# Two-layer cross-attention and feed-forward stack with residuals over batch pairs

A Trainium2 kernel in raw Bass, and a series of changes to it. Each change is traced through the code, then its result is given.

The kernel keeps all of X in SBUF, split into NG groups of two batch rows, and updates each group in place. A first loop runs three chains one group apart: chain A (first attention) on group i, chain B (first feed-forward) on i - 1 and chain C (second attention) on i - 2. A second loop runs chains D and E, the feed-forward with ternary weights, its hidden normalisation and the final residual, before SP stores each group. TensorE writes eight fixed PSUM banks, ScalarE evacuates and applies activations, VectorE does statistics, softmax reductions and residuals, and GpSimd computes rstd, context copies and bias sums. Nothing is scheduled automatically: every hand-over is a hand-placed semaphore, and in the loops its count grows with the group index.

## The inputs

The reference program's inputs, by name, type and shape:

~~~text
x: float32 [16, 256, 128]
ctx_1024: float32 [16, 64, 128]
L0_xattn_w_sim: float32 [384]
L0_xattn_b_sim: float32 [1]
L0_xattn_W_qv: float32 [512, 128]
L0_xattn_b_qv: float32 [128]
L0_ffn_Win: float32 [128, 64]
L0_ffn_bin_: float32 [64]
L0_ffn_W1: float32 [64, 16]
L0_ffn_b1: float32 [64, 16]
L0_ffn_W2: float32 [64, 16]
L0_ffn_b2: float32 [64]
L0_ffn_Wout: float32 [64, 128]
L0_ffn_bout: float32 [128]
L1_xattn_WQ: float32 [128, 128]
L1_xattn_WK: float32 [128, 128]
L1_xattn_WV: float32 [128, 128]
L1_ffn_W_fc: float32 [512, 128]
L1_ffn_ln_w: float32 [512]
L1_ffn_ln_b: float32 [512]
L1_ffn_W_proj: float32 [128, 512]
~~~

## The kernel

This version passes the check below.

~~~python
from contextlib import ExitStack
import concourse.bass as bass
from concourse import mybir
P = 128
GT = 4
EPS = 1e-5
ABSMEAN_EPS = 1e-6
ALU = mybir.AluOpType
ACT = mybir.ActivationFunctionType
F32 = mybir.dt.float32
F16 = mybir.dt.float16
AX_X = mybir.AxisListType.X
def xattn_ffn_stack(nc, x, ctx, w_sim, b_sim, W_qv, b_qv, Win, bin_, W1, b1, W2, b2, Wout, bout,
                    WQ, WK, WV, W_fc, ln_w, ln_b, W_proj, out):
    NB, S, D = x.shape
    SK = ctx.shape[1]
    NG = NB // 2
    M, INNER = W1.shape
    HID = W_fc.shape[0]
    HC = HID // P
    assert D == P and S == 2 * P and SK == 64 and M == 64 and HC == 4
    GC = GT * P
    SCALE = float(D) ** -0.5
    RELU_PE = 8
    RING = 4
    with ExitStack() as es:
        def sb(name, shape, dt=F32):
            return es.enter_context(nc.sbuf_tensor(name, shape, dt))
        def sem(name):
            return es.enter_context(nc.semaphore(name))
        bank = [es.enter_context(nc.psum_tensor(f"bank{i}", [P, 512], F32)) for i in range(8)]
        X = sb("X", [P, NG * GC])
        CTX = sb("CTX", [P, NG * P])
        ident = sb("ident", [P, P])
        ones = sb("ones", [P, P])
        neg_half = sb("neg_half", [P, GT])
        eps = sb("eps", [P, GT])
        rows = sb("rows", [13, P])
        cols = sb("cols", [P, 13])
        w1_sim, w2_sim, w3_sim = cols[:, 0:1], cols[:, 1:2], cols[:, 2:3]
        lnw_col = [cols[:, 3 + c:4 + c] for c in range(HC)]
        lnb_col = [cols[:, 7 + c:8 + c] for c in range(HC)]
        b2_col, bin_col = cols[:, 11:12], cols[:, 12:13]
        w1_in = sb("w1_in", [P, INNER])
        b1_in = sb("b1_in", [P, INNER])
        w2_in = sb("w2_in", [P, INNER])
        wqv = sb("wqv", [P, 4, P])
        keys_bias = sb("keys_bias", [P, 2, P])
        bsim = sb("bsim", [P, 1])
        win = sb("win", [P, M])
        wout = sb("wout", [P, P])
        bout_rep = sb("bout_rep", [P, P])
        wq, wk, wv = sb("wq", [P, P]), sb("wk", [P, P]), sb("wv", [P, P])
        wfc = sb("wfc", [P, HC, P])
        wpj = sb("wpj", [P, HC, P])
        w2_rep = sb("w2_rep", [P, P])
        wkq = sb("wkq", [P, P])
        wvT = sb("wvT", [P, P])
        diag = sb("diag", [P, RELU_PE, P])
        absum = sb("absum", [P, 2])
        gamma = sb("gamma", [P, 2])
        inv_gamma = sb("inv_gamma", [P, 2])
        above = sb("above", [P, 2, HID])
        below = sb("below", [P, 2, HID])
        wfcT = sb("wfcT", [P, HID], F16)
        wpjT = sb("wpjT", [P, HC, P])
        wpjT_ln = sb("wpjT_ln", [P, HC, P])
        lnb_rep = sb("lnb_rep", [P, HC, P])
        out_bias = sb("out_bias", [P, P])
        def norm_set(c):
            return {"stats": sb(f"stats{c}", [P, GT, 6]), "mv": sb(f"mv{c}", [P, GT, 2]),
                    "ve": sb(f"ve{c}", [P, GT]), "rstd": sb(f"rstd{c}", [P, GT]),
                    "xn": sb(f"xn{c}", [P, GC])}
        nA, nB, nC, nD = norm_set("A"), norm_set("B"), norm_set("C"), norm_set("D")
        xTA, xTB, xTC = sb("xTA", [P, GC]), sb("xTB", [P, GC]), sb("xTC", [P, GC])
        ctxA, ctxC = sb("ctxA", [P, P]), sb("ctxC", [P, P])
        cTA, cTC = sb("cTA", [P, P]), sb("cTC", [P, P])
        simkey = sb("simkey", [P, P])
        keysA = sb("keysA", [P, 2, P])
        keysC = sb("keysC", [P, 2, P])
        simA = sb("simA", [P, 2, P])
        mxA, mxC = sb("mxA", [P, 4]), sb("mxC", [P, 4])
        shA, shC = sb("shA", [P, 2, P]), sb("shC", [P, 2, P])
        pA, pC = sb("pA", [P, 2, P]), sb("pC", [P, 2, P])
        smA, smC = sb("smA", [P, 4]), sb("smC", [P, 4])
        rsA, rsC = sb("rsA", [P, 4]), sb("rsC", [P, 4])
        aA, aC = sb("aA", [P, 2, P]), sb("aC", [P, 2, P])
        aTA, aTC = sb("aTA", [P, 2, P]), sb("aTC", [P, 2, P])
        m4 = sb("m4", [4, 1])
        m4d = sb("m4d", [4, 4])
        gmax = sb("gmax", [P, 2])
        msh = sb("msh", [P, 4])
        eb = sb("eb", [P, 4])
        esum = sb("esum", [P, 2])
        erec = sb("erec", [P, 2])
        hc = sb("hc", [P, 2])
        w14 = sb("w14", [P, 2, P])
        prodT = sb("prodT", [P, GC])
        sB = sb("sB", [P, 2 * P])
        uP = sb("uP", [P, RING, 2 * P])
        uV = sb("uV", [P, RING, 2 * P])
        accB = sb("accB", [P, 2 * P])
        gT = sb("gT", [P, 2 * P])
        xb = sb("xb", [P, GC])
        hiD = sb("hiD", [P, GC], F16)
        loD = sb("loD", [P, GC], F16)
        gel = sb("gel", [P, GT, HID])
        statsE = sb("statsE", [P, GT, 6])
        mvE = sb("mvE", [P, GT, 2])
        veE = sb("veE", [P, GT])
        rsE = sb("rsE", [P, GT])
        gn = sb("gn", [P, GT, HID])
        gnT = sb("gnT", [P, GT, HID])
        xe = sb("xe", [P, GC])
        ld_x = sem("ld_x")
        ld_ctx, ld_rows, ld_inner, ld_qv, ld_keys, ld_in, ld_out, ld_proj, ld_ffn = (
            sem(n) for n in ("ld_ctx", "ld_rows", "ld_inner", "ld_qv", "ld_keys", "ld_in", "ld_out",
                             "ld_proj", "ld_ffn"))
        stored = sem("stored")
        (s_ones, s_id0, s_ident, s_rowsT, s_cols, s_w2rep, s_bias, s_diag, s_wkq_mm, s_wkq, s_wvT_mm,
         s_wvT, s_absum, s_absum_mm, s_gamma, s_igamma, s_above, s_below, s_quant, s_fcT, s_fcT_cp, s_pjT, s_pjT_cp,
         s_lnb, s_ob, s_ob_cp, s_pjln) = (
            sem(n) for n in ("s_ones", "s_id0", "s_ident", "s_rowsT", "s_cols", "s_w2rep", "s_bias", "s_diag",
                             "s_wkq_mm", "s_wkq", "s_wvT_mm", "s_wvT", "s_absum", "s_absum_mm", "s_gamma", "s_igamma",
                             "s_above", "s_below", "s_quant", "s_fcT", "s_fcT_cp", "s_pjT", "s_pjT_cp",
                             "s_lnb", "s_ob", "s_ob_cp", "s_pjln"))
        class Sems:
            def __init__(self, chain, names):
                for n in names.split():
                    self.__dict__[n] = sem(f"{chain}_{n}")
        NORM = "bn mv ve rstd xn xT_mm xT "
        A = Sems("A", NORM + "ctx cT_mm cT key keys_mm keys sim_mm sim mx sh p sm rs a aT_mm aT mxT_mm m4 m4d "
                 "gm_mm gmax msh eb hc_mm esum erec hc w14 hq_half hq_mm prod out_half out_mm x")
        B = Sems("B", NORM + "s_mm s uP uP_used uV acc gT xb out_half out_mm x")
        C = Sems("C", NORM + "ctx cT_mm cT keys_mm keys s_mm mx sh p sm rs a aT_mm aT out_half out_mm x")
        Dd = Sems("D", NORM + "lo fc_mm gel bn2 mv2")
        E = Sems("E", "ve rstd gn gT_mm gT xe out_mm x")
        block = es.enter_context(nc.Block())
        passed = {e: sem(f"passed_{e}") for e in ("sp", "dve", "pool")}
        def wait_alone(name, eng, semaphore, value):
            eng.wait_ge(semaphore, value)
            eng.sem_inc(passed[name], 1)
        def xg(g):
            return X[:, bass.ds(g * GC, GC)]
        def xtile(g, k):
            return X[:, bass.ds(g * GC + k * P, P)]
        def tiles(ap):
            return ap.rearrange("p (k d) -> p k d", k=GT)
        @block.sync
        def _(sp):
            def load_x(g):
                sp.dma_start(xg(g), x[bass.ds(2 * g, 2), :, :].rearrange("b (p t) d -> p b (t d)", t=2)).then_inc(ld_x, 16)
                wait_alone("sp", sp, ld_x, 16 * (g + 1))
            sp.dma_start(CTX[:, :].rearrange("k (g d) -> k g d", g=NG),
                         ctx.rearrange("(g b) k d -> (b k) g d", b=2)).then_inc(ld_ctx, 16)
            load_x(0)
            sp.dma_start(wqv[:, :, :], W_qv.rearrange("(k p) n -> p k n", p=P)).then_inc(ld_qv, 16)
            sp.dma_start(keys_bias[:, 0, :], b_qv.rearrange("(a n) -> a n", a=1).to_broadcast([P, P])).then_inc(ld_keys, 16)
            sp.dma_start(bsim[:, :], b_sim.rearrange("(a n) -> a n", a=1).to_broadcast([P, 1])).then_inc(ld_keys, 16)
            with sp.Fori(1, NG) as g:
                load_x(g)
            def store(g):
                wait_alone("sp", sp, E.x, g + 1)
                sp.dma_start(out[bass.ds(2 * g, 2), :, :].rearrange("b (p t) d -> p b (t d)", t=2), xg(g)).then_inc(stored, 16)
            with sp.Fori(0, NG) as g:
                store(g)
            sp.wait_ge(stored, 16 * NG)
        @block.gpsimd
        def _(pool):
            pool.memset(ident[:, :], 0.0).then_inc(s_id0, 1)
            pool.wait_ge(s_id0, 1)
            pool.affine_select(out=ident[:, :], in_=ident[:, :], compare_op=ALU.not_equal, fill=1.0,
                               base=0, pattern=[[-1, P]], channel_multiplier=1).then_inc(s_ident, 1)
            pool.memset(ones[:, :], 1.0).then_inc(s_ones, 1)
            pool.memset(neg_half[:, :], -0.5).then_inc(s_ones, 1)
            pool.memset(eps[:, :], EPS).then_inc(s_ones, 1)
            for src, dst in ((Win, win[:, :]), (WQ, wq[:, :]), (WK, wk[:, :]), (WV, wv[:, :])):
                pool.dma_start(dst, src).then_inc(ld_in if dst.tensor is win else ld_proj, 16)
            for half in range(2):
                pool.dma_start(wout[half * M:(half + 1) * M, :], Wout).then_inc(ld_out, 16)
            pool.dma_start(bout_rep[:, :], bout.rearrange("(a n) -> a n", a=1).to_broadcast([P, P])).then_inc(ld_out, 16)
            pool.dma_start(wfc[:, :, :], W_fc.rearrange("(c p) d -> p c d", p=P)).then_inc(ld_ffn, 16)
            pool.dma_start(wpj[:, :, :], W_proj.rearrange("d (c h) -> d c h", c=HC)).then_inc(ld_ffn, 16)
            def rstd(ch, n, g):
                pool.wait_ge(ch.mv, g + 1)
                pool.tensor_tensor(n["ve"][:, :], n["mv"][:, :, 1], eps[:, :], ALU.add).then_inc(ch.ve, 1)
                pool.wait_ge(ch.ve, g + 1)
                pool.tensor_tensor(n["rstd"][:, :], n["ve"][:, :], neg_half[:, :], ALU.pow).then_inc(ch.rstd, 1)
            def context(ch, dst, g):
                pool.tensor_copy(dst[:, :], CTX[:, bass.ds(g * P, P)]).then_inc(ch.ctx, 1)
            def sim_keys(g):
                wait_alone("pool", pool, A.cT, g + 1)
                pool.tensor_scalar(simkey[:, :], cTA[:, :], w3_sim, w1_sim, ALU.mult, ALU.add).then_inc(A.key, 1)
            def normalise(ch, p, rs, a, g):
                pool.wait_ge(ch.rs, g + 1)
                pool.tensor_tensor(a[:, :, :].rearrange("p t (b j) -> p (t b) j", b=2),
                                   p[:, :, :].rearrange("p t (b j) -> p (t b) j", b=2),
                                   rs[:, :].unsqueeze(2).to_broadcast([P, 4, SK]), ALU.mult).then_inc(ch.a, 1)
            def add_bout(g):
                pool.wait_ge(A.x, g + 1)
                pool.tensor_tensor(tiles(xb[:, :]), tiles(xg(g)),
                                   bout_rep[:, :].unsqueeze(1).to_broadcast([P, GT, P]), ALU.add).then_inc(B.xb, 1)
            pool.wait_ge(ld_ctx, 16)
            pool.wait_ge(s_ones, 3)
            pool.wait_ge(s_cols, 1)
            pool.wait_ge(ld_out, 48)
            def step(i, a, b, c):
                if a:
                    if not isinstance(i, int) or i >= 1:
                        pool.wait_ge(A.x, i)
                    context(A, ctxA, i)
                if b:
                    rstd(B, nB, i - 1)
                if a:
                    rstd(A, nA, i)
                if c:
                    if not isinstance(i, int) or i >= 3:
                        pool.wait_ge(C.keys_mm, i - 2)
                    context(C, ctxC, i - 2)
                    rstd(C, nC, i - 2)
                if a:
                    sim_keys(i)
                if b:
                    add_bout(i - 1)
                if a:
                    normalise(A, pA, rsA, aA, i)
                if c:
                    normalise(C, pC, rsC, aC, i - 2)
            step(0, True, False, False)
            step(1, True, True, False)
            with pool.Fori(2, NG) as i:
                step(i, True, True, True)
            step(NG, False, True, True)
            step(NG + 1, False, False, True)
            def add_out_bias(g):
                pool.wait_ge(C.x, g + 1)
                if not isinstance(g, int) or g >= 1:
                    pool.wait_ge(E.x, g)
                pool.tensor_tensor(tiles(xe[:, :]), tiles(xg(g)),
                                   out_bias[:, :].unsqueeze(1).to_broadcast([P, GT, P]), ALU.add).then_inc(E.xe, 1)
            def rstd_hidden(g):
                pool.wait_ge(Dd.mv2, GT * (g + 1))
                pool.tensor_tensor(veE[:, :], mvE[:, :, 1], eps[:, :], ALU.add).then_inc(E.ve, 1)
                pool.wait_ge(E.ve, g + 1)
                if not isinstance(g, int) or g >= 1:
                    pool.wait_ge(E.gn, GT * g)
                pool.tensor_tensor(rsE[:, :], veE[:, :], neg_half[:, :], ALU.pow).then_inc(E.rstd, 1)
            pool.wait_ge(s_ob_cp, 1)
            rstd(Dd, nD, 0)
            with pool.Fori(0, NG - 1) as g:
                rstd(Dd, nD, g + 1)
                add_out_bias(g)
                rstd_hidden(g)
            add_out_bias(NG - 1)
            rstd_hidden(NG - 1)
        @block.scalar
        def _(act):
            act.dma_start(rows[0:3, :], w_sim.rearrange("(a n) -> a n", a=3)).then_inc(ld_rows, 16)
            act.dma_start(rows[3:7, :], ln_w.rearrange("(a n) -> a n", a=HC)).then_inc(ld_rows, 16)
            act.dma_start(rows[7:11, :], ln_b.rearrange("(a n) -> a n", a=HC)).then_inc(ld_rows, 16)
            for half in range(2):
                h0 = half * M
                act.dma_start(rows[11:12, h0:h0 + M], b2.rearrange("(a n) -> a n", a=1)).then_inc(ld_rows, 16)
                act.dma_start(rows[12:13, h0:h0 + M], bin_.rearrange("(a n) -> a n", a=1)).then_inc(ld_rows, 16)
                for src, dst in ((W1, w1_in), (b1, b1_in), (W2, w2_in)):
                    act.dma_start(dst[h0:h0 + M, :], src).then_inc(ld_inner, 16)
            act.wait_ge(s_rowsT, 1)
            act.activation(cols[:, :], bank[6][:, 0:13], ACT.Copy).then_inc(s_cols, 1)
            act.wait_ge(s_wkq_mm, 1)
            act.activation(wkq[:, :], bank[7][:, 0:P], ACT.Copy).then_inc(s_wkq, 1)
            act.wait_ge(s_wvT_mm, 1)
            act.activation(wvT[:, :], bank[7][:, P:2 * P], ACT.Copy).then_inc(s_wvT, 1)
            act.wait_ge(ld_inner, 96)
            act.wait_ge(s_cols, 1)
            def evac_xT(ch, src, dst, g):
                act.wait_ge(ch.xT_mm, g + 1)
                act.activation(dst[:, :], src[:, :], ACT.Copy).then_inc(ch.xT, 1)
            def evac_cT(ch, src, dst, g):
                act.wait_ge(ch.cT_mm, g + 1)
                act.activation(dst[:, :], src[:, 0:P], ACT.Copy).then_inc(ch.cT, 1)
            def exps(ch, sh, p, scale, g):
                act.wait_ge(ch.sh, g + 1)
                act.activation(p[:, :, :], sh[:, :, :], ACT.Exp, scale=scale).then_inc(ch.p, 1)
            def evac_aT(ch, src, dst, g):
                act.wait_ge(ch.aT_mm, g + 1)
                act.activation(dst[:, :, :].rearrange("p t n -> p (t n)"), src[:, 0:2 * P], ACT.Copy).then_inc(ch.aT, 1)
            def relus_pe(g, lo, hi):
                for h in range(lo, hi):
                    if h >= RING:
                        act.wait_ge(B.uP_used, RELU_PE * g + h - RING + 1)
                    act.activation(uP[:, h % RING, :], sB[:, :], ACT.Relu, bias=b1_in[:, h:h + 1],
                                   scale=w1_in[:, h:h + 1]).then_inc(B.uP, 1)
            def relus_dve(g, lo, hi):
                for h in range(lo, hi):
                    n = h - RELU_PE
                    if n >= RING:
                        act.wait_ge(B.acc, (INNER - RELU_PE) * g + n - RING + 1)
                    act.activation(uV[:, n % RING, :], sB[:, :], ACT.Relu, bias=b1_in[:, h:h + 1],
                                   scale=w1_in[:, h:h + 1]).then_inc(B.uV, 1)
            def step(i, a, b, c):
                if a:
                    evac_cT(A, bank[0], cTA, i)
                if b:
                    evac_xT(B, bank[5], xTB, i - 1)
                if c:
                    evac_cT(C, bank[1], cTC, i - 2)
                    act.wait_ge(C.keys_mm, i - 1)
                    act.activation(keysC[:, :, :].rearrange("p a n -> p (a n)"), bank[1][:, 0:2 * P], ACT.Copy).then_inc(C.keys, 1)
                if a:
                    evac_xT(A, bank[0], xTA, i)
                if b:
                    act.wait_ge(B.s_mm, i)
                    act.activation(sB[:, :], bank[5][:, 0:2 * P], ACT.Identity, bias=bin_col).then_inc(B.s, 1)
                    act.wait_ge(B.s, i)
                    relus_pe(i - 1, 0, 2)
                if c:
                    evac_xT(C, bank[1], xTC, i - 2)
                if b:
                    relus_dve(i - 1, RELU_PE, RELU_PE + 2)
                if a:
                    exps(A, shA, pA, 1.0, i)
                if b:
                    relus_pe(i - 1, 2, 4)
                if a:
                    act.wait_ge(A.msh, i + 1)
                    act.activation(eb[:, :], msh[:, :], ACT.Exp).then_inc(A.eb, 1)
                if c:
                    exps(C, shC, pC, SCALE, i - 2)
                if b:
                    relus_dve(i - 1, RELU_PE + 2, RELU_PE + 4)
                if a:
                    evac_aT(A, bank[2], aTA, i)
                if b:
                    relus_pe(i - 1, 4, 6)
                if c:
                    evac_aT(C, bank[3], aTC, i - 2)
                if b:
                    relus_dve(i - 1, RELU_PE + 4, RELU_PE + 6)
                    relus_pe(i - 1, 6, RELU_PE)
                    relus_dve(i - 1, RELU_PE + 6, INNER)
            def transposed_weights():
                act.wait_ge(s_fcT, 1)
                act.activation(wfcT[:, :], bank[6][:, :], ACT.Copy).then_inc(s_fcT_cp, 1)
                act.wait_ge(s_pjT, 1)
                act.activation(wpjT[:, :, :].rearrange("p c d -> p (c d)"), bank[7][:, :], ACT.Copy).then_inc(s_pjT_cp, 1)
                act.wait_ge(s_ob, 1)
                act.activation(out_bias[:, :], bank[6][:, 0:P], ACT.Copy).then_inc(s_ob_cp, 1)
            step(0, True, False, False)
            transposed_weights()
            step(1, True, True, False)
            with act.Fori(2, NG) as i:
                step(i, True, True, True)
            step(NG, False, True, True)
            step(NG + 1, False, False, True)
            def high_half(g):
                act.wait_ge(Dd.xT_mm, g + 1)
                if not isinstance(g, int) or g >= 1:
                    act.wait_ge(Dd.fc_mm, GT * g)
                act.activation(hiD[:, :], bank[0][:, :], ACT.Copy).then_inc(Dd.xT, 1)
            def gelu(g, k):
                act.wait_ge(Dd.fc_mm, GT * g + k + 1)
                if not isinstance(g, int) or g >= 1:
                    act.wait_ge(E.gn, GT * (g - 1) + k + 1)
                act.activation(gel[:, k, :], bank[1 + k % 2][:, :], ACT.Gelu).then_inc(Dd.gel, 1)
            def evac_gT(g, k):
                act.wait_ge(E.gT_mm, GT * g + k + 1)
                act.activation(gnT[:, k, :], bank[3 + k % 2][:, :], ACT.Copy).then_inc(E.gT, 1)
            def step2(i, d, e):
                if d:
                    high_half(i)
                for k in range(GT):
                    if e:
                        evac_gT(i - 1, k)
                    if d:
                        gelu(i, k)
            step2(0, True, False)
            with act.Fori(1, NG) as i:
                step2(i, True, True)
            step2(NG, False, True)
        @block.vector
        def _(dve):
            def stats(ch, n, g):
                for k in range(GT):
                    dve.bn_stats(n["stats"][:, k, :], xtile(g, k)).then_inc(ch.bn, 1)
                wait_alone("dve", dve, ch.bn, GT * (g + 1))
                for k in range(GT):
                    last = dve.bn_aggr(n["mv"][:, k, :], n["stats"][:, k, :])
                last.then_inc(ch.mv, 1)
            def norm(ch, n, g):
                dve.wait_ge(ch.rstd, g + 1)
                for k in range(GT):
                    last = dve.tensor_scalar(n["xn"][:, k * P:(k + 1) * P], xtile(g, k), n["mv"][:, k, 0:1],
                                             n["rstd"][:, k:k + 1], ALU.subtract, ALU.mult)
                last.then_inc(ch.xn, 1)
            def by_tile(ap):
                return ap.rearrange("p t (b j) -> p (t b) j", b=2)
            def softmax_front(ch, src, mx, sh, g):
                dve.tensor_reduce(mx[:, :], by_tile(src), AX_X, ALU.max).then_inc(ch.mx, 1)
                dve.wait_ge(ch.mx, g + 1)
                dve.tensor_tensor(by_tile(sh[:, :, :]), by_tile(src),
                                  mx[:, :].unsqueeze(2).to_broadcast([P, 4, SK]), ALU.subtract).then_inc(ch.sh, 1)
            def softmax_back(ch, p, sm, rs, g):
                dve.wait_ge(ch.p, g + 1)
                dve.tensor_reduce(sm[:, :], by_tile(p[:, :, :]), AX_X, ALU.add).then_inc(ch.sm, 1)
                dve.wait_ge(ch.sm, g + 1)
                dve.reciprocal(rs[:, :], sm[:, :]).then_inc(ch.rs, 1)
            def accumulate(g, lo, hi):
                N = INNER - RELU_PE
                for n in range(lo, hi):
                    h = RELU_PE + n
                    dve.wait_ge(B.uV, N * g + n + 1)
                    if n == 0:
                        dve.tensor_scalar(accB[:, :], uV[:, 0, :], w2_in[:, h:h + 1], b2_col,
                                          ALU.mult, ALU.add).then_inc(B.acc, 1)
                    else:
                        dve.wait_ge(B.acc, N * g + n)
                        dve.scalar_tensor_tensor(accB[:, :], uV[:, n % RING, :], w2_in[:, h:h + 1], accB[:, :],
                                                 ALU.mult, ALU.add).then_inc(B.acc, 1)
            def batch_max(g):
                dve.wait_ge(A.mxT_mm, g + 1)
                dve.tensor_reduce(m4[:, :], bank[4][0:4, 0:P], AX_X, ALU.max).then_inc(A.m4, 1)
                dve.wait_ge(A.m4, g + 1)
                dve.tensor_scalar(m4d[:, :], ident[0:4, 0:4], m4[:, 0:1], None, ALU.mult).then_inc(A.m4d, 1)
            def batch_exp(g):
                dve.wait_ge(A.gm_mm, g + 1)
                dve.tensor_reduce(gmax[:, :], bank[4][:, P:P + 4].rearrange("p (t b) -> p b t", b=2), AX_X,
                                  ALU.max).then_inc(A.gmax, 1)
                dve.wait_ge(A.gmax, g + 1)
                dve.tensor_tensor(msh[:, :].rearrange("p (t b) -> p t b", b=2), mxA[:, :].rearrange("p (t b) -> p t b", b=2),
                                  gmax[:, :].unsqueeze(1).to_broadcast([P, 2, 2]), ALU.subtract).then_inc(A.msh, 1)
            def batch_mean(g):
                dve.wait_ge(A.hc_mm, g + 1)
                dve.tensor_reduce(esum[:, :], bank[4][:, P + 4:P + 8].rearrange("p (t b) -> p b t", b=2), AX_X,
                                  ALU.add).then_inc(A.esum, 1)
                dve.wait_ge(A.esum, g + 1)
                dve.reciprocal(erec[:, :], esum[:, :]).then_inc(A.erec, 1)
                dve.wait_ge(A.erec, g + 1)
                dve.tensor_tensor(hc[:, :], bank[4][:, P + 8:P + 10], erec[:, :], ALU.mult).then_inc(A.hc, 1)
                dve.wait_ge(A.hc, g + 1)
                for b in range(2):
                    last = dve.scalar_tensor_tensor(w14[:, b, :], wqv[:, 3, :], hc[:, b:b + 1], wqv[:, 0, :],
                                                    ALU.mult, ALU.add)
                last.then_inc(A.w14, 1)
            def residual(ch, src, g):
                dve.wait_ge(ch.out_mm, g + 1)
                dve.tensor_tensor(xg(g), src[:, :], xg(g), ALU.add).then_inc(ch.x, 1)
                wait_alone("dve", dve, ch.x, g + 1)
            dve.wait_ge(s_cols, 1)
            dve.wait_ge(s_ones, 1)
            dve.tensor_scalar(w2_rep[:, :], ones[:, :], w2_sim, None, ALU.mult).then_inc(s_w2rep, 1)
            dve.wait_ge(ld_keys, 32)
            dve.tensor_scalar(keys_bias[:, 1, :], ones[:, :], bsim[:, 0:1], None, ALU.mult).then_inc(s_bias, 1)
            dve.wait_ge(s_bias, 1)
            dve.wait_ge(ld_qv, 16)
            dve.wait_ge(s_ident, 1)
            N = INNER - RELU_PE
            def step(i, a, b, c):
                if a:
                    wait_alone("dve", dve, ld_x, 16 * (i + 1))
                    stats(A, nA, i)
                if b:
                    norm(B, nB, i - 1)
                if c:
                    norm(C, nC, i - 2)
                if a:
                    norm(A, nA, i)
                    dve.wait_ge(A.keys_mm, i + 1)
                    dve.tensor_tensor(keysA[:, :, :].rearrange("p a n -> p (a n)"), bank[0][:, P:3 * P],
                                      keys_bias[:, :, :].rearrange("p a n -> p (a n)"), ALU.add).then_inc(A.keys, 1)
                    dve.wait_ge(A.sim_mm, i + 1)
                    dve.wait_ge(A.keys, i + 1)
                    dve.tensor_tensor(simA[:, :, :], bank[2][:, 0:2 * P].rearrange("p (t n) -> p t n", t=2),
                                      keysA[:, 1:2, :].to_broadcast([P, 2, P]), ALU.add).then_inc(A.sim, 1)
                    dve.wait_ge(A.sim, i + 1)
                    softmax_front(A, simA[:, :, :], mxA, shA, i)
                if b:
                    accumulate(i - 1, 0, 1)
                if c:
                    dve.wait_ge(C.s_mm, i - 1)
                    softmax_front(C, bank[3][:, 0:2 * P].rearrange("p (t n) -> p t n", t=2), mxC, shC, i - 2)
                if a:
                    batch_max(i)
                    softmax_back(A, pA, smA, rsA, i)
                    batch_exp(i)
                if b:
                    accumulate(i - 1, 1, 2)
                if c:
                    softmax_back(C, pC, smC, rsC, i - 2)
                if b:
                    accumulate(i - 1, 2, 3)
                if a:
                    batch_mean(i)
                if b:
                    accumulate(i - 1, 3, 5)
                if a:
                    dve.wait_ge(A.hq_mm, i + 1)
                    dve.tensor_tensor(prodT[:, :], bank[4][:, :], xTA[:, :], ALU.mult).then_inc(A.prod, 1)
                if b:
                    accumulate(i - 1, 5, 7)
                if c:
                    residual(C, bank[6], i - 2)
                if b:
                    accumulate(i - 1, 7, N)
                    dve.wait_ge(B.uP_used, RELU_PE * i)
                    dve.wait_ge(B.acc, N * i)
                    dve.tensor_tensor(gT[:, :], bank[5][:, 0:2 * P], accB[:, :], ALU.add).then_inc(B.gT, 1)
                if a:
                    residual(A, bank[7], i)
                    stats(B, nB, i)
                if b:
                    dve.wait_ge(B.out_mm, i)
                    dve.wait_ge(B.xb, i)
                    dve.tensor_tensor(xg(i - 1), bank[6][:, :], xb[:, :], ALU.add).then_inc(B.x, 1)
                    wait_alone("dve", dve, B.x, i)
                    stats(C, nC, i - 1)
            def quantise():
                dve.wait_ge(ld_ffn, 32)
                for k, w in enumerate((wfc, wpj)):
                    dve.tensor_reduce(absum[:, k:k + 1], w[:, :, :].rearrange("p c d -> p (c d)"), AX_X, ALU.add,
                                      apply_absolute_value=True).then_inc(s_absum, 1)
                dve.wait_ge(s_absum_mm, 1)
                dve.tensor_scalar(gamma[:, :], bank[6][:, 16:18], 1.0 / (HID * D), ABSMEAN_EPS, ALU.mult, ALU.add).then_inc(s_gamma, 1)
                dve.wait_ge(s_gamma, 1)
                dve.reciprocal(inv_gamma[:, :], gamma[:, :]).then_inc(s_igamma, 1)
                dve.wait_ge(s_igamma, 1)
                for k, w in enumerate((wfc, wpj)):
                    flat = w[:, :, :].rearrange("p c d -> p (c d)")
                    dve.tensor_scalar(above[:, k, :], flat, inv_gamma[:, k:k + 1], 0.5, ALU.mult, ALU.is_gt).then_inc(s_above, 1)
                    dve.tensor_scalar(below[:, k, :], flat, inv_gamma[:, k:k + 1], -0.5, ALU.mult, ALU.is_lt).then_inc(s_above, 1)
                    dve.wait_ge(s_above, 2 * (k + 1))
                    dve.tensor_tensor(flat, above[:, k, :], below[:, k, :], ALU.subtract).then_inc(s_quant, 1)
                for c in range(HC):
                    dve.tensor_scalar(lnb_rep[:, c, :], ones[:, :], lnb_col[c], None, ALU.mult).then_inc(s_lnb, 1)
                dve.wait_ge(s_pjT_cp, 1)
                for c in range(HC):
                    dve.tensor_scalar(wpjT_ln[:, c, :], wpjT[:, c, :], lnw_col[c], None, ALU.mult).then_inc(s_pjln, 1)
            def diagonals():
                dve.wait_ge(ld_inner, 96)
                for h in range(RELU_PE):
                    dve.tensor_scalar(diag[:, h, :], ident[:, :], w2_in[:, h:h + 1], None, ALU.mult).then_inc(s_diag, 1)
            step(0, True, False, False)
            diagonals()
            quantise()
            step(1, True, True, False)
            with dve.Fori(2, NG) as i:
                step(i, True, True, True)
            step(NG, False, True, True)
            step(NG + 1, False, False, True)
            def low_half(g):
                dve.wait_ge(Dd.xT, g + 1)
                dve.tensor_tensor(loD[:, :], bank[0][:, :], hiD[:, :], ALU.subtract).then_inc(Dd.lo, 1)
            def hidden_stats(g, k):
                wait_alone("dve", dve, Dd.gel, GT * g + k + 1)
                dve.bn_stats(statsE[:, k, :], gel[:, k, :]).then_inc(Dd.bn2, 1)
            def hidden_aggr(g):
                wait_alone("dve", dve, Dd.bn2, GT * (g + 1))
                for k in range(GT):
                    dve.bn_aggr(mvE[:, k, :], statsE[:, k, :]).then_inc(Dd.mv2, 1)
            def hidden_norm(g, k):
                dve.tensor_scalar(gn[:, k, :], gel[:, k, :], mvE[:, k, 0:1], rsE[:, k:k + 1],
                                  ALU.subtract, ALU.mult).then_inc(E.gn, 1)
            def step2(i, d, e):
                if e:
                    dve.wait_ge(E.rstd, i)
                    for k in range(GT):
                        hidden_norm(i - 1, k)
                if d:
                    low_half(i)
                    for k in range(GT):
                        hidden_stats(i, k)
                    hidden_aggr(i)
                if e:
                    dve.wait_ge(E.out_mm, i)
                    dve.wait_ge(E.xe, i)
                    dve.tensor_tensor(xg(i - 1), bank[5][:, :], xe[:, :], ALU.add).then_inc(E.x, 1)
            stats(Dd, nD, 0)
            norm(Dd, nD, 0)
            step2(0, True, False)
            stats(Dd, nD, 1)
            norm(Dd, nD, 1)
            with dve.Fori(1, NG - 1) as i:
                step2(i, True, True)
                stats(Dd, nD, i + 1)
                norm(Dd, nD, i + 1)
            step2(NG - 1, True, True)
            step2(NG, False, True)
        @block.tensor
        def _(pe):
            def xT(ch, n, dst, g):
                pe.wait_ge(ch.xn, g + 1)
                for k in range(GT):
                    last = pe.transpose(dst[:, k * P:(k + 1) * P], n["xn"][:, k * P:(k + 1) * P], ident[:, :])
                last.then_inc(ch.xT_mm, 1)
            def cT(ch, src, dst, g):
                pe.wait_ge(ch.ctx, g + 1)
                pe.transpose(dst[:, 0:P], src[:, :], ident[:, :]).then_inc(ch.cT_mm, 1)
            def scores(ch, done, xt, keys, dst, g):
                for t in range(2):
                    for b in range(2):
                        k = 2 * b + t
                        last = pe.matmul(dst[:, t * P + b * SK:t * P + (b + 1) * SK], xt[:, k * P:(k + 1) * P],
                                         keys[:, b * SK:(b + 1) * SK], start=True, stop=True)
                last.then_inc(done, 1)
            def aT(ch, a, dst, g):
                pe.wait_ge(ch.a, g + 1)
                for t in range(2):
                    last = pe.transpose(dst[:, t * P:(t + 1) * P], a[:, t, :], ident[:, :])
                last.then_inc(ch.aT_mm, 1)
            def sum_units(g, lo, hi):
                for h in range(lo, hi):
                    pe.wait_ge(B.uP, RELU_PE * g + h + 1)
                    mm = pe.matmul(bank[5][:, 0:2 * P], diag[:, h, :], uP[:, h % RING, :], start=(h == 0),
                                   stop=(h == RELU_PE - 1))
                    mm.then_inc(B.uP_used, 1)
            def outA(g):
                pe.wait_ge(A.w14, g + 1)
                pe.wait_ge(A.prod, g + 1)
                for b in range(2):
                    rows_b = slice(b * SK, (b + 1) * SK)
                    for t in range(2):
                        k = 2 * b + t
                        o = bank[7][:, k * P:(k + 1) * P]
                        pe.matmul(o, aTA[rows_b, t, :], keysA[rows_b, 0, :], start=True, stop=False)
                        pe.matmul(o, xTA[:, k * P:(k + 1) * P], w14[:, b, :], start=False, stop=False)
                        last = pe.matmul(o, prodT[:, k * P:(k + 1) * P], wqv[:, 2, :], start=False, stop=True)
                    if b == 0:
                        last.then_inc(A.out_half, 1)
                        pe.wait_ge(A.out_half, g + 1)
                last.then_inc(A.out_mm, 1)
            def outB(g):
                pe.wait_ge(B.gT, g + 1)
                for b in range(2):
                    rows_b = slice(b * M, (b + 1) * M)
                    for t in range(2):
                        k = 2 * b + t
                        last = pe.matmul(bank[6][:, k * P:(k + 1) * P], gT[rows_b, t * P:(t + 1) * P], wout[rows_b, :],
                                         start=True, stop=True)
                    if b == 0:
                        last.then_inc(B.out_half, 1)
                        pe.wait_ge(B.out_half, g + 1)
                last.then_inc(B.out_mm, 1)
            def outC(g):
                pe.wait_ge(C.aT, g + 1)
                pe.wait_ge(B.x, g + 1)
                for b in range(2):
                    rows_b = slice(b * SK, (b + 1) * SK)
                    for t in range(2):
                        k = 2 * b + t
                        last = pe.matmul(bank[6][:, k * P:(k + 1) * P], aTC[rows_b, t, :], keysC[rows_b, 1, :],
                                         start=True, stop=True)
                    if b == 0:
                        last.then_inc(C.out_half, 1)
                        pe.wait_ge(C.out_half, g + 1)
                last.then_inc(C.out_mm, 1)
            pe.wait_ge(s_ident, 1)
            pe.wait_ge(ld_rows, 112)
            pe.transpose(bank[6][:, 0:13], rows[:, :], ident[0:13, 0:13]).then_inc(s_rowsT, 1)
            pe.wait_ge(ld_proj, 48)
            pe.matmul(bank[7][:, 0:P], wk[:, :], wq[:, :], start=True, stop=True).then_inc(s_wkq_mm, 1)
            pe.wait_ge(s_wkq, 1)
            pe.transpose(bank[7][:, P:2 * P], wv[:, :], ident[:, :]).then_inc(s_wvT_mm, 1)
            pe.wait_ge(s_wvT, 1)
            pe.wait_ge(s_w2rep, 1)
            pe.wait_ge(ld_qv, 16)
            pe.wait_ge(ld_in, 16)
            pe.wait_ge(ld_out, 48)
            pe.wait_ge(s_ones, 1)
            def step(i, a, b, c):
                if a:
                    cT(A, ctxA, bank[0], i)
                if b:
                    xT(B, nB, bank[5], i - 1)
                if c:
                    cT(C, ctxC, bank[1], i - 2)
                if a:
                    pe.wait_ge(A.cT, i + 1)
                    pe.matmul(bank[0][:, P:2 * P], cTA[:, :], wqv[:, 1, :], start=True, stop=True)
                    pe.matmul(bank[0][:, 2 * P:3 * P], w2_rep[:, :], cTA[:, :], start=True, stop=True).then_inc(A.keys_mm, 1)
                if c:
                    pe.wait_ge(C.cT, i - 1)
                    pe.matmul(bank[1][:, 0:P], wkq[:, :], cTC[:, :], start=True, stop=True)
                    pe.matmul(bank[1][:, P:2 * P], cTC[:, :], wvT[:, :], start=True, stop=True).then_inc(C.keys_mm, 1)
                if b:
                    pe.wait_ge(B.xT, i)
                    for half in range(2):
                        last = pe.matmul(bank[5][half * M:(half + 1) * M, 0:2 * P], win[:, :],
                                         xTB[:, half * 2 * P:(half + 1) * 2 * P], start=True, stop=True)
                    last.then_inc(B.s_mm, 1)
                if a:
                    pe.wait_ge(A.keys, i + 1)
                    xT(A, nA, bank[0], i)
                if c:
                    pe.wait_ge(C.keys, i - 1)
                    xT(C, nC, bank[1], i - 2)
                if a:
                    pe.wait_ge(A.xT, i + 1)
                    pe.wait_ge(A.key, i + 1)
                    scores(A, A.sim_mm, xTA, simkey, bank[2], i)
                if b:
                    if isinstance(i, int) and i == 1:
                        pe.wait_ge(s_diag, RELU_PE)
                    sum_units(i - 1, 0, 2)
                if c:
                    pe.wait_ge(C.xT, i - 1)
                    scores(C, C.s_mm, xTC, keysC[:, 0, :], bank[3], i - 2)
                if a:
                    pe.wait_ge(A.mx, i + 1)
                    pe.transpose(bank[4][0:4, 0:P], mxA[:, :], ident[:, :]).then_inc(A.mxT_mm, 1)
                if b:
                    sum_units(i - 1, 2, 3)
                if a:
                    pe.wait_ge(A.m4d, i + 1)
                    pe.matmul(bank[4][:, P:P + 4], ones[0:4, :], m4d[:, :], start=True, stop=True).then_inc(A.gm_mm, 1)
                if b:
                    sum_units(i - 1, 3, 4)
                if a:
                    aT(A, aA, bank[2], i)
                    pe.wait_ge(A.eb, i + 1)
                    pe.matmul(bank[4][:, P + 4:P + 8], ones[:, :], eb[:, :], start=True, stop=True)
                    for b_ in range(2):
                        for t in range(2):
                            k = 2 * b_ + t
                            last = pe.matmul(bank[4][:, P + 8 + b_:P + 9 + b_], nA["xn"][:, k * P:(k + 1) * P],
                                             eb[:, 2 * t + b_:2 * t + b_ + 1], start=(t == 0), stop=(t == 1))
                    last.then_inc(A.hc_mm, 1)
                if b:
                    sum_units(i - 1, 4, 5)
                if c:
                    aT(C, aC, bank[3], i - 2)
                if a:
                    pe.wait_ge(A.aT, i + 1)
                    pe.wait_ge(A.hc, i + 1)
                    for b_ in range(2):
                        rows_b = slice(b_ * SK, (b_ + 1) * SK)
                        last = pe.matmul(bank[4][:, b_ * 2 * P:(b_ + 1) * 2 * P], ctxA[rows_b, :],
                                         aTA[rows_b, :, :].rearrange("p t n -> p (t n)"), start=True, stop=True)
                        if b_ == 0:
                            last.then_inc(A.hq_half, 1)
                            pe.wait_ge(A.hq_half, i + 1)
                    last.then_inc(A.hq_mm, 1)
                if b:
                    sum_units(i - 1, 5, 7)
                if c:
                    outC(i - 2)
                if b:
                    sum_units(i - 1, 7, RELU_PE)
                if a:
                    outA(i)
                if b:
                    if c:
                        pe.wait_ge(C.x, i - 1)
                    outB(i - 1)
            def quantised():
                pe.wait_ge(s_absum, 2)
                pe.matmul(bank[6][:, 16:18], ones[:, :], absum[:, :], start=True, stop=True).then_inc(s_absum_mm, 1)
                pe.wait_ge(s_quant, 1)
                for c in range(HC):
                    last = pe.transpose(bank[6][:, c * P:(c + 1) * P], wfc[:, c, :], ident[:, :])
                last.then_inc(s_fcT, 1)
                pe.wait_ge(s_quant, 2)
                pe.wait_ge(A.x, 1)
                for c in range(HC):
                    last = pe.transpose(bank[7][:, c * P:(c + 1) * P], wpj[:, c, :], ident[:, :])
                last.then_inc(s_pjT, 1)
                pe.wait_ge(s_pjT_cp, 1)
                pe.wait_ge(s_fcT_cp, 1)
                pe.wait_ge(s_lnb, HC)
                for c in range(HC):
                    last = pe.matmul(bank[6][:, 0:P], lnb_rep[:, c, :], wpjT[:, c, :], start=(c == 0), stop=(c == HC - 1))
                last.then_inc(s_ob, 1)
                pe.wait_ge(s_ob_cp, 1)
            step(0, True, False, False)
            quantised()
            step(1, True, True, False)
            with pe.Fori(2, NG) as i:
                step(i, True, True, True)
            step(NG, False, True, True)
            step(NG + 1, False, False, True)
            def up(g, k):
                n = GT * g + k
                if k >= 2 or not isinstance(g, int) or g >= 1:
                    pe.wait_ge(Dd.gel, n - 1)
                o = bank[1 + k % 2][:, :]
                pe.matmul(o, hiD[:, k * P:(k + 1) * P], wfcT[:, :], start=True, stop=False)
                pe.matmul(o, loD[:, k * P:(k + 1) * P], wfcT[:, :], start=False, stop=True).then_inc(Dd.fc_mm, 1)
            def turn(g, k):
                n = GT * g + k
                pe.wait_ge(E.gn, n + 1)
                if k >= 2 or not isinstance(g, int) or g >= 1:
                    pe.wait_ge(E.gT, n - 1)
                for c in range(HC):
                    last = pe.transpose(bank[3 + k % 2][:, c * P:(c + 1) * P], gn[:, k, c * P:(c + 1) * P], ident[:, :])
                last.then_inc(E.gT_mm, 1)
            def down(g, k):
                pe.wait_ge(E.gT, GT * g + k + 1)
                if k == 0 and (not isinstance(g, int) or g >= 1):
                    pe.wait_ge(E.x, g)
                for c in range(HC):
                    last = pe.matmul(bank[5][:, k * P:(k + 1) * P], gnT[:, k, c * P:(c + 1) * P], wpjT_ln[:, c, :],
                                     start=(c == 0), stop=(c == HC - 1))
                if k == GT - 1:
                    last.then_inc(E.out_mm, 1)
            def step2(i, d, e):
                if d:
                    if not isinstance(i, int) or i >= 1:
                        pe.wait_ge(Dd.lo, i)
                    xT(Dd, nD, bank[0], i)
                for k in range(GT):
                    if e:
                        turn(i - 1, k)
                    if d:
                        if k == 0:
                            pe.wait_ge(Dd.lo, i + 1)
                        up(i, k)
                    if e and k >= 1:
                        down(i - 1, k - 1)
                if e:
                    down(i - 1, GT - 1)
            pe.wait_ge(s_pjln, HC)
            step2(0, True, False)
            step2(1, True, True)
            with pe.Fori(2, NG) as i:
                step2(i, True, True)
            step2(NG, False, True)
_INS = ["x", "ctx_1024", "L0_xattn_w_sim", "L0_xattn_b_sim", "L0_xattn_W_qv", "L0_xattn_b_qv", "L0_ffn_Win",
        "L0_ffn_bin_", "L0_ffn_W1", "L0_ffn_b1", "L0_ffn_W2", "L0_ffn_b2", "L0_ffn_Wout", "L0_ffn_bout",
        "L1_xattn_WQ", "L1_xattn_WK", "L1_xattn_WV", "L1_ffn_W_fc", "L1_ffn_ln_w", "L1_ffn_ln_b",
        "L1_ffn_W_proj"]
def kernel(**inputs):
    import numpy as np
    import concourse.bacc as bacc
    from concourse.bass_utils import run_bass_kernel_spmd
    nc = bacc.Bacc("TRN2", target_bir_lowering=False, num_devices=1)
    arrays, args = {}, []
    for name in _INS:
        a = np.ascontiguousarray(inputs[name])
        arrays[f"in_{name}"] = a
        args.append(nc.dram_tensor(f"in_{name}", a.shape, mybir.dt.from_np(a.dtype), kind="ExternalInput").ap())
    shape = inputs["x"].shape
    out = nc.dram_tensor("out_0", shape, F32, kind="ExternalOutput").ap()
    xattn_ffn_stack(nc, *args, out)
    r = run_bass_kernel_spmd(nc, [arrays], core_ids=[0])
    return r.results[0]["out_0"]
~~~

## The check

Each version is built for the chip and then run in the instruction-level simulator with its race detector on. The run must end, and the outputs must be finite and agree with the reference within bounds. A version can fail by a data race (a PSUM bank conflict among them), a semaphore race, a deadlock, NaN or inf, wrong values, a read of memory that it has not written, or a refusal by the build. The simulator fills memory that was never written with NaN and refuses most reads of bytes that still belong to an earlier tile.

## Change 1, to the kernel above

~~~diff
--- before.py
+++ after.py
@@ -623,9 +623,6 @@
                         pe.matmul(o, aTA[rows_b, t, :], keysA[rows_b, 0, :], start=True, stop=False)
                         pe.matmul(o, xTA[:, k * P:(k + 1) * P], w14[:, b, :], start=False, stop=False)
                         last = pe.matmul(o, prodT[:, k * P:(k + 1) * P], wqv[:, 2, :], start=False, stop=True)
-                    if b == 0:
-                        last.then_inc(A.out_half, 1)
-                        pe.wait_ge(A.out_half, g + 1)
                 last.then_inc(A.out_mm, 1)
             def outB(g):
                 pe.wait_ge(B.gT, g + 1)
~~~

The change removes from outA the A.out_half increment and wait that stood between the b == 0 and b == 1 matmuls into bank[7]. Two things are to be checked: whether the aTA[rows_b] matmuls of the two row halves are never in flight together on bank[7], and whether A.out_mm on the last matmul covers every write to bank[7] that residual reads.

`outA` issues twelve matmuls into `bank[7]`, three for each k. The first of each three takes `aTA[rows_b, t, :]` and `keysA[rows_b, 0, :]`, at partitions 0-63 for b == 0 and at 64-127 for b == 1, so the halves are different row tiles of 64 rows. Each writes 128 fp32 columns over all 128 partitions. Between the fourth matmul (k = 1) and the seventh (k = 2) stand only the full-height `xTA` and `prodT` matmuls. The last waits, on `A.w14` and `A.prod`, precede all twelve.

The PSUM page of the Trainium skill says that two row tiles may not access one bank at the same time, that software must order them, and that four or more fp32 columns raise the collision error. Starting in program order does not keep them from overlapping, and disjoint columns are no protection.

`A.out_mm` sits on the `prodT` matmul of k = 3. Matmuls complete in program order, so `residual` is held behind all twelve. That place holds, but in group 0 the two halves already write `bank[7]` with no wait between them.

Verdict: it fails with a data race.

Result: the version failed with a data race.

~~~text
PsumBankConflict: PSUM bank conflict (core 0): PE WRITE(bank7) and the earlier PE WRITE(bank7) both use PSUM bank 7, partitions 0-31, and nothing orders them: the earlier instruction is PE instruction #29 and engine PE is only synchronized with PE instructions through #25. PSUM collision: two Tensor Engine matmuls from different row tiles (stationary operands at SBUF partitions 0 and 64, tiling mode 64x128) write the same PSUM bank quadrant (partitions 0-127 and 0-127) without ordering. The PE array runs different row tiles of one tiling mode concurrently; on trn2 this is NRT error 1004 (PSUM_COLLISION) at 4 or more fp32 columns per matmul and silently wrong sums at 1-2 columns. Order the two with a semaphore wait, or put them on different banks. (neuron-cc's scheduler fences such pairs, in a pass concourse does not run; Tile serializes the accesses to each PSUM bank.)
[cut]
~~~

## Change 2, to the kernel above

~~~diff
--- before.py
+++ after.py
@@ -1,4 +1,5 @@
 from contextlib import ExitStack
+from types import SimpleNamespace
 import concourse.bass as bass
 from concourse import mybir
 P = 128
@@ -124,17 +125,15 @@
                              "s_wkq_mm", "s_wkq", "s_wvT_mm", "s_wvT", "s_absum", "s_absum_mm", "s_gamma", "s_igamma",
                              "s_above", "s_below", "s_quant", "s_fcT", "s_fcT_cp", "s_pjT", "s_pjT_cp",
                              "s_lnb", "s_ob", "s_ob_cp", "s_pjln"))
-        class Sems:
-            def __init__(self, chain, names):
-                for n in names.split():
-                    self.__dict__[n] = sem(f"{chain}_{n}")
+        def stage_sems(chain, names):
+            return SimpleNamespace(**{n: sem(f"{chain}_{n}") for n in names.split()})
         NORM = "bn mv ve rstd xn xT_mm xT "
-        A = Sems("A", NORM + "ctx cT_mm cT key keys_mm keys sim_mm sim mx sh p sm rs a aT_mm aT mxT_mm m4 m4d "
+        A = stage_sems("A", NORM + "ctx cT_mm cT key keys_mm keys sim_mm sim mx sh p sm rs a aT_mm aT mxT_mm m4 m4d "
                  "gm_mm gmax msh eb hc_mm esum erec hc w14 hq_half hq_mm prod out_half out_mm x")
-        B = Sems("B", NORM + "s_mm s uP uP_used uV acc gT xb out_half out_mm x")
-        C = Sems("C", NORM + "ctx cT_mm cT keys_mm keys s_mm mx sh p sm rs a aT_mm aT out_half out_mm x")
-        Dd = Sems("D", NORM + "lo fc_mm gel bn2 mv2")
-        E = Sems("E", "ve rstd gn gT_mm gT xe out_mm x")
+        B = stage_sems("B", NORM + "s_mm s uP uP_used uV acc gT xb out_half out_mm x")
+        C = stage_sems("C", NORM + "ctx cT_mm cT keys_mm keys s_mm mx sh p sm rs a aT_mm aT out_half out_mm x")
+        Dd = stage_sems("D", NORM + "lo fc_mm gel bn2 mv2")
+        E = stage_sems("E", "ve rstd gn gT_mm gT xe out_mm x")
         block = es.enter_context(nc.Block())
         passed = {e: sem(f"passed_{e}") for e in ("sp", "dve", "pool")}
         def wait_alone(name, eng, semaphore, value):
@@ -247,7 +246,10 @@
                 pool.tensor_tensor(rsE[:, :], veE[:, :], neg_half[:, :], ALU.pow).then_inc(E.rstd, 1)
             pool.wait_ge(s_ob_cp, 1)
             rstd(Dd, nD, 0)
-            with pool.Fori(0, NG - 1) as g:
+            rstd(Dd, nD, 1)
+            add_out_bias(0)
+            rstd_hidden(0)
+            with pool.Fori(1, NG - 1) as g:
                 rstd(Dd, nD, g + 1)
                 add_out_bias(g)
                 rstd_hidden(g)
~~~

The change builds the semaphore groups with stage_sems and SimpleNamespace in place of class Sems, and peels the first iteration of the second gpsimd loop. Two things are to be checked: whether A, B, C, Dd and E hold the same distinct semaphores under the same names, and whether the peeled calls and Fori(1, NG - 1) visit each group once, with every needed wait on E.x and E.gn.

`stage_sems` calls `sem(f"{chain}_{n}")` once for every n in `names.split()` and stores the result under attribute n. The chain letters and name strings are unchanged, and `Dd` still passes "D". No name repeats within a string, and the prefix separates `A.x` from `B.x`. The five strings hold 41, 18, 24, 12 and 8 names, so 103 distinct semaphores exist under the names the engines use.

`rstd(Dd, nD, ...)` takes groups 0 and 1 before the loop and g + 1 = 2 to NG - 1 inside it. `add_out_bias` and `rstd_hidden` take group 0 in the peeled calls, 1 to NG - 2 in the loop and NG - 1 after it. Each group is visited once, in rising order.

In the peeled calls g is the integer 0, so `not isinstance(g, int) or g >= 1` skips the waits on `E.x` and `E.gn`. Their counts would be 0, and `xe` and `rsE` have no earlier reader. The waits `C.x` >= 1, `Dd.mv2` >= 4 and `E.ve` >= 1 remain. From g = 1 the loop issues `E.x` >= g and `E.gn` >= 4g.

Verdict: it passes the check.

Result: the version passed the check.

## Change 3, to the kernel above

~~~diff
--- before.py
+++ after.py
@@ -240,7 +240,7 @@
                                    out_bias[:, :].unsqueeze(1).to_broadcast([P, GT, P]), ALU.add).then_inc(E.xe, 1)
             def rstd_hidden(g):
                 pool.wait_ge(Dd.mv2, GT * (g + 1))
-                pool.tensor_tensor(veE[:, :], mvE[:, :, 1], eps[:, :], ALU.add).then_inc(E.ve, 1)
+                pool.tensor_scalar(veE[:, :], mvE[:, :, 1], EPS, 1.0, ALU.add, ALU.mult).then_inc(E.ve, 1)
                 pool.wait_ge(E.ve, g + 1)
                 if not isinstance(g, int) or g >= 1:
                     pool.wait_ge(E.gn, GT * g)
@@ -382,8 +382,8 @@
             def stats(ch, n, g):
                 for k in range(GT):
                     dve.bn_stats(n["stats"][:, k, :], xtile(g, k)).then_inc(ch.bn, 1)
-                wait_alone("dve", dve, ch.bn, GT * (g + 1))
                 for k in range(GT):
+                    dve.wait_ge(ch.bn, GT * g + k + 1)
                     last = dve.bn_aggr(n["mv"][:, k, :], n["stats"][:, k, :])
                 last.then_inc(ch.mv, 1)
             def norm(ch, n, g):
@@ -444,7 +444,7 @@
             def residual(ch, src, g):
                 dve.wait_ge(ch.out_mm, g + 1)
                 dve.tensor_tensor(xg(g), src[:, :], xg(g), ALU.add).then_inc(ch.x, 1)
-                wait_alone("dve", dve, ch.x, g + 1)
+                dve.wait_ge(ch.x, g + 1)
             dve.wait_ge(s_cols, 1)
             dve.wait_ge(s_ones, 1)
             dve.tensor_scalar(w2_rep[:, :], ones[:, :], w2_sim, None, ALU.mult).then_inc(s_w2rep, 1)
~~~

The change gives rstd_hidden an immediate EPS through tensor_scalar, splits the ch.bn wait in stats into one per bn_aggr, and uses a plain wait_ge in residual. Two things are to be checked: whether each bn_aggr is held until the bn_stats of its own stats slice has completed, and whether dve.wait_ge(ch.x, g + 1) orders the write of xg(g) before the following bn_stats reads.

In `stats` the four `dve.bn_stats` are issued first, each writing `n["stats"][:, k, :]` and raising `ch.bn` by 1. Each chain has its own `bn` semaphore and no other line raises it, so group g moves it from 4g to 4g + 4. VectorE's queue is strict FIFO, so slice k supplies increment 4g + k + 1. That is the count in `dve.wait_ge(ch.bn, GT * g + k + 1)`, and the `bn_aggr` behind it reads only slice k.

In `residual` the `tensor_tensor` that writes `xg(g)` carries `.then_inc(ch.x, 1)`, once per group, so `ch.x` reaches g + 1 only on completion of that write. `dve.wait_ge(ch.x, g + 1)` stands in the same stream ahead of `stats(B, nB, i)`, so its `bn_stats` cannot start earlier. The increment of `passed["dve"]` that has gone was awaited by no line.

`rstd_hidden` now adds `EPS` and multiplies by 1.0, the same sum as with the buffer filled with `EPS`. Its waits on `Dd.mv2`, `E.ve` and `E.gn` are untouched.

Verdict: it passes the check.

Result: the version passed the check.

## Change 4, to the kernel above

~~~diff
--- before.py
+++ after.py
@@ -183,13 +183,13 @@
             pool.dma_start(wpj[:, :, :], W_proj.rearrange("d (c h) -> d c h", c=HC)).then_inc(ld_ffn, 16)
             def rstd(ch, n, g):
                 pool.wait_ge(ch.mv, g + 1)
-                pool.tensor_tensor(n["ve"][:, :], n["mv"][:, :, 1], eps[:, :], ALU.add).then_inc(ch.ve, 1)
+                pool.tensor_scalar(n["ve"][:, :], n["mv"][:, :, 1], EPS, 1.0, ALU.add, ALU.mult).then_inc(ch.ve, 1)
                 pool.wait_ge(ch.ve, g + 1)
                 pool.tensor_tensor(n["rstd"][:, :], n["ve"][:, :], neg_half[:, :], ALU.pow).then_inc(ch.rstd, 1)
             def context(ch, dst, g):
                 pool.tensor_copy(dst[:, :], CTX[:, bass.ds(g * P, P)]).then_inc(ch.ctx, 1)
             def sim_keys(g):
-                wait_alone("pool", pool, A.cT, g + 1)
+                pool.wait_ge(A.cT, g + 1)
                 pool.tensor_scalar(simkey[:, :], cTA[:, :], w3_sim, w1_sim, ALU.mult, ALU.add).then_inc(A.key, 1)
             def normalise(ch, p, rs, a, g):
                 pool.wait_ge(ch.rs, g + 1)
@@ -201,7 +201,7 @@
                 pool.tensor_tensor(tiles(xb[:, :]), tiles(xg(g)),
                                    bout_rep[:, :].unsqueeze(1).to_broadcast([P, GT, P]), ALU.add).then_inc(B.xb, 1)
             pool.wait_ge(ld_ctx, 16)
-            pool.wait_ge(s_ones, 3)
+            pool.wait_ge(s_ones, 2)
             pool.wait_ge(s_cols, 1)
             pool.wait_ge(ld_out, 48)
             def step(i, a, b, c):
~~~

The change gives rstd an immediate EPS through tensor_scalar, uses a plain wait on A.cT in sim_keys, and lowers the gpsimd wait on s_ones from 3 to 2. Two things are to be checked: whether simkey is computed only after cTA has been written for that group, and whether the memset of eps is ordered before every remaining read of eps, including the one in rstd_hidden.

`cTA` is written by ScalarE in `evac_cT(A, bank[0], cTA, i)`, which raises `A.cT` once per group on completion. `pool.wait_ge(A.cT, g + 1)` stands ahead of the `tensor_scalar` that reads `cTA`, so `simkey` is computed from the finished copy of group g. The dropped `sem_inc` raised `passed["pool"]`, which no line awaits.

The memsets of `ones`, `neg_half` and `eps` each raise `s_ones`, in that order. Each Q7 core is strict FIFO, and the GPSIMD page of the Trainium skill says an instruction completes only when all eight cores are done. A count of 2 therefore means that `ones` and `neg_half` are written, and of the three buffers `rstd` now reads only `neg_half`.

The `eps` memset lies outside that wait, and the one read left is in `rstd_hidden`, in the second phase. Before it, `rstd(A, nA, 0)` queues a `tensor_scalar` behind the memset and then waits for `A.ve` >= 1. All eight cores have finished that instruction by then, and each ran its share of the `eps` memset first. The read is ordered.

Verdict: it passes the check.

Result: the version passed the check.

## Change 5, to the kernel above

~~~diff
--- before.py
+++ after.py
@@ -456,7 +456,7 @@
             N = INNER - RELU_PE
             def step(i, a, b, c):
                 if a:
-                    wait_alone("dve", dve, ld_x, 16 * (i + 1))
+                    dve.wait_ge(ld_x, 16 * (i + 1))
                     stats(A, nA, i)
                 if b:
                     norm(B, nB, i - 1)
@@ -511,7 +511,7 @@
                     dve.wait_ge(B.out_mm, i)
                     dve.wait_ge(B.xb, i)
                     dve.tensor_tensor(xg(i - 1), bank[6][:, :], xb[:, :], ALU.add).then_inc(B.x, 1)
-                    wait_alone("dve", dve, B.x, i)
+                    dve.wait_ge(B.x, i)
                     stats(C, nC, i - 1)
             def quantise():
                 dve.wait_ge(ld_ffn, 32)
@@ -550,11 +550,11 @@
                 dve.wait_ge(Dd.xT, g + 1)
                 dve.tensor_tensor(loD[:, :], bank[0][:, :], hiD[:, :], ALU.subtract).then_inc(Dd.lo, 1)
             def hidden_stats(g, k):
-                wait_alone("dve", dve, Dd.gel, GT * g + k + 1)
+                dve.wait_ge(Dd.gel, GT * g + k + 1)
                 dve.bn_stats(statsE[:, k, :], gel[:, k, :]).then_inc(Dd.bn2, 1)
             def hidden_aggr(g):
-                wait_alone("dve", dve, Dd.bn2, GT * (g + 1))
                 for k in range(GT):
+                    dve.wait_ge(Dd.bn2, GT * g + k + 1)
                     dve.bn_aggr(mvE[:, k, :], statsE[:, k, :]).then_inc(Dd.mv2, 1)
             def hidden_norm(g, k):
                 dve.tensor_scalar(gn[:, k, :], gel[:, k, :], mvE[:, k, 0:1], rsE[:, k:k + 1],
~~~

The change replaces the vector engine's wait_alone calls on ld_x, B.x and Dd.gel with plain wait_ge, and splits the Dd.bn2 wait into one per bn_aggr. Two things are to be checked: whether each plain wait holds the bn_stats behind it until xg or gel is complete, and whether each bn_aggr in hidden_aggr starts only after its own statsE slice is written.

`load_x` adds 16 to `ld_x`, and SP then waits for `16 * (g + 1)` before the next load. Only one X load is in flight, so no later load can fill the count, and the full `16 * (i + 1)` means that group i has landed; the DMA page of the Trainium skill requires the full 16 for that. `B.x` is raised once per group by the `tensor_tensor` writing `xg(i - 1)`, so count i marks that write complete. `Dd.gel` is raised by each `gelu`; ScalarE is strict FIFO, so count `GT * g + k + 1` marks `gel[:, k, :]`. Each wait precedes its `bn_stats` in the VectorE stream. The lost increment of `passed["dve"]` is awaited nowhere.

`hidden_stats` runs for k = 0 to 3 before `hidden_aggr`, and each `bn_stats` raises `Dd.bn2`, taking it from 4g to 4g + 4 in FIFO order. `bn_aggr` k waits for 4g + k + 1 and reads only `statsE[:, k, :]`, the slice behind that increment. All four still raise `Dd.mv2`, so `rstd_hidden` waits for 4(g + 1) as it must.

Verdict: it passes the check.

Result: the version passed the check.

## Change 6, on top of change 3

~~~diff
--- before.py
+++ after.py
@@ -240,7 +240,7 @@
                                    out_bias[:, :].unsqueeze(1).to_broadcast([P, GT, P]), ALU.add).then_inc(E.xe, 1)
             def rstd_hidden(g):
                 pool.wait_ge(Dd.mv2, GT * (g + 1))
-                pool.tensor_scalar(veE[:, :], mvE[:, :, 1], EPS, 1.0, ALU.add, ALU.mult).then_inc(E.ve, 1)
+                pool.tensor_tensor(veE[:, :], mvE[:, :, 1], eps[:, :], ALU.add).then_inc(E.ve, 1)
                 pool.wait_ge(E.ve, g + 1)
                 if not isinstance(g, int) or g >= 1:
                     pool.wait_ge(E.gn, GT * g)
~~~

The change makes rstd_hidden compute veE with tensor_tensor and the eps buffer again, in place of tensor_scalar with the immediate EPS. Two things are to be checked: whether the memset of eps is ordered before rstd_hidden reads it through the wait on s_ones, and whether veE is rewritten only after the previous group's ALU.pow into rsE has read it.

The memsets of `ones`, `neg_half` and `eps` raise `s_ones` by 1 each, and nothing else raises it. `pool.wait_ge(s_ones, 3)` stands in the GpSimd stream ahead of the first `step`, so passing it needs all three memsets complete, that of `eps` included. `rstd_hidden` comes later in the same stream, and no line writes `eps` again. The buffer is `[P, GT]`, the shape of `mvE[:, :, 1]`, and holds `EPS`, so the sum equals that of the version it starts from.

`veE` is written under `E.ve`, and the `ALU.pow` reads it after `pool.wait_ge(E.ve, g + 1)`. Group 0 has no earlier reader. For g >= 1 the write stands behind `pool.wait_ge(Dd.mv2, GT * (g + 1))`. The last four of those increments come from `hidden_aggr(g)`, which VectorE reaches in `step2` only behind `dve.wait_ge(E.rstd, i)` with i = g.

`E.rstd` reaches g when the `ALU.pow` of group g - 1 completes. For g = 1, `Dd.mv2` >= 8 implies `E.rstd` >= 1. The old `veE` has been read before it is overwritten.

Verdict: it passes the check.

Result: the version passed the check.
